# A change to a kernel

A Trainium2 kernel in Tile for eight cores. Each change is traced through the code before it is run; then its result is given, and at the end why.

## The reference

~~~python
import numpy as np
import jax
import jax.numpy as jnp
def _softmax(x, axis=-1):
    return jax.nn.softmax(x, axis=axis)
def _gelu(x):
    return jax.nn.gelu(x, approximate=True)
def _silu(x):
    return jax.nn.silu(x)
def _sigmoid(x):
    return jax.nn.sigmoid(x)
def _layernorm(x, axis=-1, eps=1e-5):
    m = jnp.mean(x, axis=axis, keepdims=True)
    v = jnp.var(x, axis=axis, keepdims=True)
    return (x - m) / jnp.sqrt(v + eps)
def _scatter_add(tgt, idx, src, axis=0):
    return tgt.at[idx].add(src)
def _segment_sum(src, seg, n):
    return jax.ops.segment_sum(src, seg, n)
kernel_name = 'mk_rec_standalone_d1_rec_c916c6'
def setup_float32(seed: int = 0):
    np.random.seed(seed)
    _w = jnp.asarray
    def _rec_inputs():
        import jax
        import jax.numpy as jnp
        _rk = jax.random.key(0)
        r_embedded_features = -0.000611745 + 1.00059 * jax.random.normal(jax.random.fold_in(_rk, 1), (1024, 39, 16), jnp.float32)
        return r_embedded_features
    r_embedded_features = _rec_inputs()
    def _L0_rec_setup():
        import jax, jax.numpy as jnp
        import numpy as np
        B, F0, D = (4096, 39, 16)
        CIN = [128, 128, 128]
        def _cin_layer(X0, Xi, W, b):
            H = W.shape[0]
            F0_, Fi = (X0.shape[1], Xi.shape[1])
            Wr = W.reshape(H, F0_, Fi)
            return jnp.einsum('hjk,bjd,bkd->bhd', Wr, X0, Xi) + b[None, :, None]
        key = jax.random.key(0)
        ks = jax.random.split(key, 4)
        x = jax.random.normal(ks[0], (B, F0, D), dtype=jnp.float32)
        fields = [F0] + CIN
        inp = {'embedded_features': x}
        for i in range(len(CIN)):
            cin = F0 * fields[i]
            cout = fields[i + 1]
            kw = jax.random.fold_in(ks[1], i)
            inp[f'W{i}'] = jax.random.normal(kw, (cout, cin), dtype=jnp.float32) / np.sqrt(cin)
            inp[f'b{i}'] = jnp.zeros((cout,), dtype=jnp.float32)
        return inp
    _L0_rec_all = _L0_rec_setup()
    _L0_rec_in = {k: v for k, v in _L0_rec_all.items() if k in ('W0', 'b0', 'W1', 'b1', 'W2', 'b2', )}
    del _L0_rec_all
    return {
        "r_embedded_features": r_embedded_features,
        "L0_rec_W0": _L0_rec_in["W0"],
        "L0_rec_b0": _L0_rec_in["b0"],
        "L0_rec_W1": _L0_rec_in["W1"],
        "L0_rec_b1": _L0_rec_in["b1"],
        "L0_rec_W2": _L0_rec_in["W2"],
        "L0_rec_b2": _L0_rec_in["b2"],
    }
def reference_float32(r_embedded_features, L0_rec_W0, L0_rec_b0, L0_rec_W1, L0_rec_b1, L0_rec_W2, L0_rec_b2):
    import jax
    import jax.numpy as jnp
    def _L0_rec_ref(embedded_features, W0, b0, W1, b1, W2, b2):
        import jax, jax.numpy as jnp
        import numpy as np
        B, F0, D = (4096, 39, 16)
        CIN = [128, 128, 128]
        def _cin_layer(X0, Xi, W, b):
            H = W.shape[0]
            F0_, Fi = (X0.shape[1], Xi.shape[1])
            Wr = W.reshape(H, F0_, Fi)
            return jnp.einsum('hjk,bjd,bkd->bhd', Wr, X0, Xi) + b[None, :, None]
        X0 = embedded_features
        Ws = [(W0, b0), (W1, b1), (W2, b2)]
        Xi = X0
        res = []
        for W, b in Ws:
            Xi = _cin_layer(X0, Xi, W, b)
            res.append(Xi.sum(axis=2))
        return jnp.concatenate(res, axis=1)
    y = _L0_rec_ref(r_embedded_features, L0_rec_W0, L0_rec_b0, L0_rec_W1, L0_rec_b1, L0_rec_W2, L0_rec_b2)
    return y
_drawn_inputs = setup_float32
def setup_float32(seed=0):
    import zlib
    import numpy as np
    out = dict(_drawn_inputs(seed))
    spreads = {'L0_rec_b0': (0.0, 0.1), 'L0_rec_b1': (0.0, 0.1), 'L0_rec_b2': (0.0, 0.1)}
    factors = {}
    for name, (base, spread) in spreads.items():
        noise = np.random.default_rng([zlib.crc32(name.encode()), seed]).standard_normal(out[name].shape)
        drawn = base * np.exp(spread * noise) if base else spread * noise
        out[name] = jnp.asarray(drawn.astype(out[name].dtype))
    for name, factor in factors.items():
        out[name] = (out[name] * factor).astype(out[name].dtype)
    return out
def setup_inputs():
    return {k: jnp.asarray(v).astype(jnp.bfloat16) for k, v in setup_float32(0).items()}
def reference(**inputs):
    out = reference_float32(**{k: v.astype(jnp.float32) for k, v in inputs.items()})
    return jax.tree.map(lambda v: v.astype(jnp.bfloat16), out)
~~~

## The kernel

This version passes the check below.

~~~python
from contextlib import ExitStack
import concourse.bass as bass
from concourse import mybir
from concourse.masks import make_identity
BF = mybir.dt.bfloat16
F32 = mybir.dt.float32
ACTF = mybir.ActivationFunctionType
MULT = mybir.AluOpType.mult
ADD = mybir.AluOpType.add
ET = mybir.EngineType
AXX = mybir.AxisListType.X
F = 39
D = 16
H = 128
P = 128
NB = [16, 32, 32, 32, 16]
NC = len(NB)
B0 = [sum(NB[:c]) for c in range(NC)]
BL = B0[-1]
PEB = (0, 1, 3, 4)
XR = 59
def input_shard_spec():
    return {"r_embedded_features": (("core_a", "core_b", "hbm"), None, None),
            "L0_rec_W2": (("core_a", "core_b", "hbm"), None)}
def view(ap, dims, off=0, parts=None, p0=0):
    p = ap.ap[0]
    return bass.AP(ap.tensor, ap.offset + p0 * p[0] + off, [[p[0], parts or p[1]]] + [list(x) for x in dims])
def kernel(tc, ins, outs):
    nc = tc.nc
    x0 = ins["r_embedded_features"]
    w0, w1, w2 = (ins["L0_rec_W%d" % i] for i in range(3))
    b0, b1, b2 = (ins["L0_rec_b%d" % i] for i in range(3))
    out = outs[0]
    with (
        tc.tile_pool(name="const", bufs=1) as cst,
        tc.tile_pool(name="zp", bufs=4) as zp,
        tc.tile_pool(name="bp", bufs=2) as bp,
        tc.tile_pool(name="ps", bufs=2, space=bass.MemoryType.PSUM) as ps,
        tc.tile_pool(name="ps1", bufs=1, space=bass.MemoryType.PSUM) as ps1,
        tc.tile_pool(name="dr", bufs=1, space=bass.MemoryType.DRAM) as dr,
        ExitStack() as ms,
    ):
        ms.enter_context(tc.manual_schedule(engines={ET.PE, ET.DVE, ET.Activation, ET.SP, ET.Pool}))
        def ctile(shape, dt, name):
            return cst.tile(shape, dt, name=name)
        wb = ctile([P, 58, F], BF, "wb")
        w1n = bp.tile([P, F * H], BF, name="w1n", tag="wn", bufs=1)
        bb = ctile([P, 3], BF, "bb")
        w0v = w0[:, :].rearrange("h (j k) -> h j k", j=F)
        def load_w1(a, b):
            nc.sync.dma_start(out=w1n[:, a * H:b * H], in_=w1[:, a * H:b * H])
        xt0 = ctile([P, 256], BF, "xt0")
        xt = ctile([F, 2048], BF, "xt")
        xs = dr.tile([XR, 2048], BF, name="xs")
        x0v = x0[:, :, :].rearrange("b j d -> j b d")
        def load_x(dst, r0, r1, ba, bb_):
            nc.sync.dma_start(out=dst[r0:r1, ba * D:bb_ * D].rearrange("p (b d) -> p b d", d=D),
                              in_=x0v[r0 % F:r0 % F + r1 - r0, ba:bb_, :])
        nc.vector.memset(xt0[64:P, :], 0.0)
        load_x(xt0, 0, F, 0, NB[0])
        load_x(xt0, F, 64, 0, NB[0])
        nc.sync.dma_start(out=wb[:, 0:F, :], in_=w0v)
        nc.sync.dma_start(out=wb[:, F:58, :], in_=w0v[:, 0:58 - F, :])
        load_w1(36, 39)
        load_w1(0, 4)
        e1_ = B0[2]
        load_x(xs, 0, F, 0, e1_)
        load_x(xs, F, XR, NB[0], e1_)
        ident = ctile([P, P], BF, "ident")
        make_identity(nc, ident[:])
        load_w1(4, 12)
        for i, b in enumerate((b0, b1, b2)):
            nc.sync.dma_start(out=bb[:, i:i + 1], in_=b[:].unsqueeze(1))
        b1x = ctile([P, H], BF, "b1x")
        b2w = ctile([P, H], BF, "b2w")
        def load_bx(t, bias):
            v = bias[:]
            nc.sync.dma_start(out=t[:], in_=bass.AP(v.tensor, v.offset, [[0, P], [1, H]]))
        load_bx(b1x, b1)
        load_w1(12, 20)
        wz = ctile([P, 512], BF, "wz")
        nc.vector.memset(wz[:], 0.0)
        def warm(k, n=512):
            wp = ps1.tile([P, 512], F32, name="wp", tag="acc1")
            for _ in range(k):
                nc.tensor.matmul(wp[:, 0:n], lhsT=wz[:, 0:P], rhs=wz[:, 0:n], start=True, stop=True)
        warm(5)
        idd = ctile([P, 59], BF, "idd")
        nc.vector.tensor_copy(out=idd[:, 0:F], in_=ident[:, 0:F])
        nc.vector.tensor_copy(out=idd[:, F:59], in_=ident[:, 0:59 - F])
        sel = ctile([P, 8, 3, F], BF, "sel")
        nc.vector.tensor_copy(out=sel[:, 7, :, :], in_=view(ident[:], [[0, 3], [1, F]]))
        nc.vector.tensor_copy(out=sel[:, 0:7, :, :], in_=view(idd[:], [[3, 7], [1, 3], [1, F]]))
        rsel = ctile([P, 4, 4, 32], BF, "rsel")
        mask = ctile([P, 8], F32, "mask")
        mask2 = ctile([P, 2], F32, "mask2")
        xq = ctile([P, 16, 40], BF, "xq")
        e1 = ctile([P, P], BF, "e1")
        e16 = ctile([P, P], BF, "e16")
        bf = ctile([P, 3], F32, "bf")
        b2x = ctile([P, 1], F32, "b2x")
        for r in range(4):
            nc.scalar.copy(out=rsel[:, r, :, :], in_=view(ident[:], [[0, 4], [4, 32]], r))
        nc.gpsimd.memset(xq[:, :, 39:40], 1.0)
        for t, val in ((e1, 1.0), (e16, float(D))):
            nc.gpsimd.memset(t[:], 0.0)
            nc.gpsimd.memset(t[0:1, :], val)
        def small_consts():
            nc.vector.tensor_reduce(out=mask[:], in_=ident[:].rearrange("p (b d) -> p b d", d=D), axis=AXX, op=ADD)
            nc.vector.tensor_reduce(out=mask2[:], in_=mask[:].rearrange("p (q e) -> p e q", e=2), axis=AXX, op=ADD)
            nc.vector.tensor_scalar_mul(out=b2x[:], in0=bf[:, 2:3], scalar1=16.0)
        wa = ctile([P, F, 58], BF, "wa")
        nc.gpsimd.tensor_copy(out=wa[:, :, F:58], in_=wb[:, 0:F, 0:58 - F])
        nc.gpsimd.tensor_copy(out=wa[:, 33:F, 0:F], in_=wb[:, 33:F, :])
        ws = ctile([P, 7, 3, F], BF, "ws")
        w0t = ctile([117, 7, H], BF, "w0t")
        def w0_add(eng, a, b):
            ns = 3 if b < 7 else 2
            eng.tensor_tensor(out=ws[:, a:b, 0:ns, :], in0=view(wa[:], [[3, b - a], [1, ns], [59, F]], 3 * a),
                                    in1=view(wb[:], [[3 * F, b - a], [F, ns], [F + 1, F]], 3 * F * a), op=ADD)
        def w0_tr():
            for a, b in ((0, 4), (4, 7)):
                tpw = ps1.tile([117, b - a, H], BF, name="tpw", tag="res") if a == 0 else \
                    ps.tile([117, b - a, H], BF, name="tpw", tag="t")
                for t in range(a, b):
                    m = 117 if t < 6 else 78
                    nc.tensor.transpose(tpw[0:m, t - a, :], view(ws[:], [[1, m]], t * 117), ident[:])
                if a == 0:
                    nc.scalar.copy(out=w0t[:, 0:4, :], in_=tpw[:])
                else:
                    nc.scalar.copy(out=w0t[:, 4:6, :], in_=tpw[:, 0:2, :])
                    nc.scalar.copy(out=w0t[0:78, 6, :], in_=tpw[0:78, 2, :])
        ar = ctile([117, 2048], BF, "ar")
        xsv = xs[:, :]
        XW = xsv.ap[0][0]
        def xsrc(dims, off):
            return bass.AP(xsv.tensor, xsv.offset + off, [list(x) for x in dims])
        def load_bt(c):
            n, o = NB[c] * D, B0[c] * D
            bt = bp.tile([117, 7, n], BF, name="bt", tag="bt")
            nc.sync.dma_start(out=ar[:, o:o + n], in_=xsrc([[0, 3], [XW, F], [1, n]], o))
            for s in range(3):
                nt = 7 if s < 2 else 6
                nc.sync.dma_start(out=bt[s * F:(s + 1) * F, 0:nt, :], in_=xsrc([[XW, F], [3 * XW, nt], [1, n]], o + s * XW))
            return bt
        def load_xr_nat(c, xr=None):
            n, o = NB[c] * D, B0[c] * D
            xr = xr or bp.tile([P, 12, n], BF, name="xr", tag="xr")
            nc.sync.dma_start(out=xr[:, 9:12, :], in_=xsrc([[0, 128], [XW, 3], [1, n]], o + 36 * XW))
            return xr
        def load_xg(c, xr, g, eng=None):
            n, o = NB[c] * D, B0[c] * D
            (eng or nc.sync).dma_start(out=xr[:, g, :], in_=xsrc([[XW, 4], [0, 32], [1, n]], o + 4 * g * XW))
        def load_xr(c, xr, ga, gb, eng=None):
            n, o = NB[c] * D, B0[c] * D
            for j in range(4):
                (eng or nc.sync).dma_start(out=xr[32 * j:32 * j + 32, ga:gb, :],
                                           in_=xsrc([[0, 32], [4 * XW, gb - ga], [1, n]], o + (4 * ga + j) * XW))
        w1t = ctile([P, F, H], BF, "w1t")
        w2t = ctile([P, F, H], BF, "w2t")
        w2p = ctile([P, 5, H], BF, "w2p")
        w2m = ctile([P, 624], BF, "w2m")
        def w2_load():
            v = w2[:, :]
            nc.sync.dma_start(out=w2p[0:112, :, :], in_=bass.AP(v.tensor, v.offset, [[640, 7], [F * H, 16], [1, 640]]))
            nc.sync.dma_start(out=w2p[112:128, 0:4, :], in_=w2[:, 35 * H:39 * H])
        def w2_share():
            tpw = ps.tile([P, 624], BF, name="tpw3", tag="t")
            for b in range(5):
                m = 128 if b < 4 else 112
                nc.tensor.transpose(tpw[:, b * 128:b * 128 + m], w2p[0:m, b, :], ident[0:m, 0:m])
            nc.scalar.copy(out=w2m[:], in_=tpw[:])
            return gather(w2m[:], 624, "w2g")
        def w2_place(w2g, b):
            na = 8 if b < 4 else 7
            nc.scalar.copy(out=view(w2t[:], [[5 * H, na], [16, 8], [1, 16]], b * H),
                           in_=view(w2g[:], [[16, na], [624, 8], [1, 16]], b * 128))
        def prep_w(dst, i0, srcs, eng=0, defer=None):
            for q in range(0, len(srcs), 8):
                n = min(8, len(srcs) - q)
                tpw = ps.tile([P, 8, H], BF, name="tpw2", tag="t")
                for i in range(n):
                    nc.tensor.transpose(tpw[:, i, :], srcs[q + i], ident[:])
                if defer is not None:
                    defer.append(lambda tpw=tpw, q=q, n=n: (nc.vector.tensor_copy if eng else nc.scalar.copy)(
                        out=dst[:, i0 + q:i0 + q + n, :], in_=tpw[:, 0:n, :]))
                elif eng:
                    nc.vector.tensor_copy(out=dst[:, i0 + q:i0 + q + n, :], in_=tpw[:, 0:n, :])
                else:
                    nc.scalar.copy(out=dst[:, i0 + q:i0 + q + n, :], in_=tpw[:, 0:n, :])
        def w1g(g):
            return [view(w1n[:], [[4, 128]], 4 * g * H + r) for r in range(4)]
        x1 = ctile([P, 2048], BF, "x1")
        def l1_mm(acc, z, m, a, b, last=6):
            for t in range(a, b):
                nc.tensor.matmul(acc[:], lhsT=w0t[0:m, t, :], rhs=z[0:m, t - a, :], start=(t == 0), stop=(t == last))
        def rep_x1(c):
            n, o = NB[c] * D, B0[c] * D
            xk = bp.tile([P, 4, n], BF, name="xk", tag="xk")
            for r in range(4):
                rp = ps.tile([P, n], F32, name="rp", tag="g" if r < 2 else "t")
                nc.tensor.matmul(rp[:], lhsT=view(rsel[:], [[1, 128]], r * 128), rhs=x1[:, o:o + n], start=True, stop=True)
                nc.scalar.copy(out=xk[:, r, :], in_=rp[:])
            return xk
        def x1_evac(c, acc):
            n, o = NB[c] * D, B0[c] * D
            nc.scalar.activation(out=x1[:, o:o + n], in_=acc[:], func=ACTF.Identity, bias=bf[:, 0:1])
        nps = []
        xq_evac = []
        def l1_first():
            n = NB[0] * D
            ap_ = ps.tile([117, n], F32, name="selp", tag="g")
            nc.tensor.matmul(ap_[:], lhsT=view(sel[:], [[1, 117]], 7 * 117), rhs=xt0[:], start=True, stop=True)
            nc.scalar.copy(out=ar[:, 0:n], in_=ap_[:])
            nc.scalar.copy(out=wa[:, 0:33, 0:F], in_=wb[:, 0:33, :])
            for g in range(3):
                load_xg(0, xr[0], g)
            load_w1(20, 28)
            zs = []
            bqs = []
            for q in range(4):
                a, b = 2 * q, min(2 * q + 2, 7)
                m = 117 if b < 7 else 78
                bq = ps.tile([117, 2, n], F32, name="selp", tag=("acc2", "g")[q % 2])
                for t in range(a, b):
                    nc.tensor.matmul(bq[0:m, t - a, :], lhsT=view(sel[:], [[1, m]], t * 117), rhs=xt0[:],
                                     start=True, stop=True)
                bqs.append((bq, m, a, b))
            for q in (0, 1, 3, 2):
                bq, m, a, b = bqs[q]
                if q == 2:
                    nc.vector.memset(view(wb[:], [[F + 1, F]]), 0.0)
                    w0_add(nc.vector, 0, 4)
                    w0_add(nc.vector, 4, 6)
                    w0_add(nc.vector, 6, 7)
                    load_xr(0, xr[0], 3, 9, nc.gpsimd)
                z = ctile([117, 2, n], BF, "z0%d" % q)
                nc.vector.tensor_tensor(out=z[0:m, 0:b - a, :], in0=bq[0:m, 0:b - a, :],
                                        in1=view(ar[:], [[0, b - a], [1, n]], 0, parts=m), op=MULT)
                zs.append((z, m, a, b))
            warm(3)
            prep_w(w1t, 36, [view(w1n[:], [[1, 128]], j * H) for j in (36, 37, 38)])
            late = []
            prep_w(w1t, 0, w1g(0), 1, late)
            w0_tr()
            nc.vector.tensor_copy(out=bf[:], in_=bb[:])
            late.pop()()
            np0 = ps.tile([P, 2, n], F32, name="np0", tag="acc2")
            for i in range(2):
                nc.tensor.matmul(np0[:, i, :], lhsT=view(ident[:], [[0, 128]], 36 + i),
                                 rhs=xt0[:], start=True, stop=True)
            acc = ps1.tile([P, n], F32, name="acc1", tag="acc1")
            for z, m, a, b in zs:
                l1_mm(acc, z, m, a, b, 5)
            x1_evac(0, acc)
            np1 = ps.tile([P, n], F32, name="np1", tag="t")
            nc.tensor.matmul(np1[:], lhsT=view(ident[:], [[0, 128]], 38), rhs=xt0[:], start=True, stop=True)
            prep_w(w1t, 4, w1g(1) + w1g(2), 0, late)
            zn = zp.tile([P, 3, n], BF, name="zs", tag="zs", bufs=4)
            nc.vector.tensor_tensor(out=zn[:, 0:2, :], in0=np0[:], in1=view(x1[:], [[0, 2], [1, n]], 0), op=MULT)
            nc.vector.tensor_tensor(out=zn[:, 2, :], in0=np1[:], in1=x1[:, 0:n], op=MULT)
            xk = bp.tile([P, 4, n], BF, name="xk", tag="xk")
            for h in range(2):
                rp = ps.tile([P, 2, n], F32, name="rp", tag="g")
                for r in range(2):
                    nc.tensor.matmul(rp[:, r, :], lhsT=view(rsel[:], [[1, 128]], (2 * h + r) * 128), rhs=x1[:, 0:n],
                                     start=True, stop=True)
                nc.scalar.copy(out=xk[:, 2 * h:2 * h + 2, :], in_=rp[:])
            late.pop()()
            nps.append(zn)
            return xk
        def l1_z(c, bt, a, b, eng, tag):
            n, o = NB[c] * D, B0[c] * D
            m = 117 if b < 7 else 78
            z = zp.tile([P, b - a, n], BF, name="zl", **tag)
            eng.tensor_tensor(out=z[0:m, :, :], in0=bt[0:m, a:b, :],
                              in1=view(ar[:], [[0, b - a], [1, n]], o, parts=m), op=MULT)
            return z
        def layer1(c, bt, mid=None, z7=None):
            n, o = NB[c] * D, B0[c] * D
            acc = ps1.tile([P, n], F32, name="acc1", tag="acc1")
            for a, b in ((0, 2), (2, 4), (4, 6), (6, 7)) if c == 1 else ((0, 3), (3, 6), (6, 7)):
                m = 117 if b < 7 else 78
                z = z7 if b == 7 and z7 else l1_z(c, bt, a, b, nc.vector, dict(tag="z"))
                l1_mm(acc, z, m, a, b)
            x1_evac(c, acc)
            if c == 1:
                return None
            xd = dr.tile([P, n], BF, name="xd%d" % c)
            nc.sync.dma_start(out=xd[:, :], in_=x1[:, o:o + n])
            if mid:
                mid()
            xk = bp.tile([P, 4, n], BF, name="xk", tag="xk")
            xdv = xd[:, :]
            nc.sync.dma_start(out=xk[:], in_=bass.AP(xdv.tensor, xdv.offset, [[0, 4], [4 * n, 32], [1, 4 * n]]))
            return xk
        x2t = ctile([P, 16, P], BF, "x2t")
        G = ctile([P, 40, P], BF, "G")
        G4 = ctile([P, 40, NB[-1]], BF, "G4")
        def l2_acc(c):
            n, ng = NB[c] * D, NB[c] // 8
            if c == NC - 1:
                accs = [ps.tile([P, H], F32, name="acc2", tag="acc2")[:], ps1.tile([P, H], F32, name="acc2b", tag="acc1")[:]]
                for a in accs:
                    nc.tensor.matmul(a, lhsT=e1[:], rhs=b1x[:], start=True, stop=False)
                return accs
            acc = ps.tile([P, n], F32, name="acc2", tag="acc2")
            if c in PEB:
                nc.tensor.matmul(acc[:], lhsT=e1[:], rhs=view(b1x[:], [[0, ng], [1, H]]), start=True, stop=False)
            return [acc[:, i * H:(i + 1) * H] for i in range(ng)] + [acc[:]]
        def l2_mm(c, acc, k, z, stop, groups=None):
            ng = NB[c] // 8
            for i in groups or range(ng):
                nc.tensor.matmul(acc[i], lhsT=z[:, i * H:(i + 1) * H], rhs=w1t[:, k, :],
                                 start=(c not in PEB and i == 0 and k == 36),
                                 stop=stop and (i == ng - 1 or c == NC - 1))
        def nat_z(c, xr, eng):
            n, o = NB[c] * D, B0[c] * D
            if eng is nc.vector:
                z = zp.tile([P, 3, n], BF, name="zs", tag="zs", bufs=4)
                eng.tensor_tensor(out=z[:], in0=xr[:, 9:12, :], in1=view(x1[:], [[0, 3], [1, n]], o), op=MULT)
            else:
                z = zp.tile([P, 3, n], BF, name="nz", tag="nz", bufs=1)
                for i in range(3):
                    eng.tensor_tensor(out=z[:, i, :], in0=xr[:, 9 + i, :], in1=x1[:, o:o + n], op=MULT)
            return z
        def l2_nat(c, acc, z):
            for i in range(3):
                l2_mm(c, acc, 36 + i, z[:, i, :], False)
        def l2_unit(c, acc, xr, xk, r, ga, gb, last=False):
            n = NB[c] * D
            z = zp.tile([P, gb - ga, n], BF, name="z", tag="z")
            nc.vector.tensor_tensor(out=z[:], in0=xr[:, ga:gb, :], in1=view(xk[:], [[0, gb - ga], [1, n]], r * n), op=MULT)
            if last and c == NC - 1:
                for i in range(NB[c] // 8):
                    for g in range(ga, gb):
                        l2_mm(c, acc, 4 * g + r, z[:, g - ga, :], g == gb - 1, [i])
            else:
                for g in range(ga, gb):
                    l2_mm(c, acc, 4 * g + r, z[:, g - ga, :], last and g == gb - 1)
        def l2_gz(c, xr, xk, g):
            n = NB[c] * D
            z = zp.tile([P, 4, n], BF, name="zs", tag="zs", bufs=4)
            nc.vector.tensor_tensor(out=z[:], in0=xk[:], in1=view(xr[:], [[0, 4], [1, n]], g * n), op=MULT)
            return z
        def l2_g(c, acc, xr, xk, g, last=False, z=None):
            if z is None:
                z = l2_gz(c, xr, xk, g)
            for r in range(4):
                l2_mm(c, acc, 4 * g + r, z[:, r, :], last and r == 3)
        def l2_end(c, acc):
            t0 = B0[c] // 8
            if c not in PEB:
                nt = NB[c] // 8
                raw = zp.tile([P, nt, H], F32, name="raw", tag="raw", bufs=1)
                nc.scalar.copy(out=raw[:], in_=acc[-1].rearrange("p (t k) -> p t k", k=H))
                nc.gpsimd.tensor_tensor(out=x2t[:, t0:t0 + nt, :], in0=raw[:], in1=view(b1x[:], [[0, nt], [1, H]]), op=ADD)
            elif c < NC - 1:
                nc.scalar.copy(out=x2t[:, t0:t0 + NB[c] // 8, :], in_=acc[-1])
            else:
                for i in range(NB[c] // 8):
                    nc.scalar.copy(out=x2t[:, t0 + i, :], in_=acc[i])
        bd = ctile([P, 16, 2, 40], BF, "bd")
        def prep_bd_x():
            tpx = ps1.tile([P, 16, 40], BF, name="tpx", tag="res")
            for t in range(16):
                nc.tensor.transpose(tpx[:, t, 0:F], xt[0:F, t * 128:(t + 1) * 128], ident[0:F, 0:F])
            return lambda: nc.scalar.copy(out=xq[:, :, 0:F], in_=tpx[:, :, 0:F])
        def prep_bd(a, b_):
            for b in range(a, b_):
                nc.scalar.activation(out=bd[:, :, b, :], in_=xq[:], func=ACTF.Copy, scale=mask2[:, b:b + 1])
        def gram_g(c):
            nt, t0 = NB[c] // 8, B0[c] // 8
            gps = [ps.tile([P, nt, 2, 40], F32, name="gp", tag=("g", "t")[i % 2]) for i in range(4)]
            for t in range(nt):
                for i in range(4):
                    nc.tensor.matmul(gps[i][:, t, :, :], lhsT=x2t[32 * i:32 * i + 32, t0 + t, :],
                                     rhs=bd[32 * i:32 * i + 32, t0 + t, :, :], start=True, stop=True)
            for i in range(4):
                dst = view(G[:], [[8, nt], [1, 2], [P, 40]], B0[c] + 2 * i)
                if c == NC - 1:
                    dst = view(G4[:], [[8, nt], [1, 2], [NB[c], 40]], 2 * i)
                if c == NC - 1 and i % 2 == 1 or c == NC - 2 and i == 3:
                    pend.append((dst, gps[i]))
                else:
                    nc.scalar.copy(out=dst, in_=gps[i][:])
        pend = []
        def flush():
            for dst, gp in pend:
                nc.vector.tensor_copy(out=dst, in_=gp[:])
            pend.clear()
        r0s = ctile([P, P], BF, "r0s")
        r0t = ctile([P, 48, D - 2], F32, "r0t")
        def r0_sum(a, b):
            v = x1[:, a * D:b * D].rearrange("p (b d) -> p b d", d=D)
            w = D // 2
            while w:
                t = r0s[:, a:b].unsqueeze(2) if w == 1 else r0t[:, 0:b - a, D - 2 * w:D - w]
                nc.gpsimd.tensor_tensor(out=t, in0=v[:, :, 0:w], in1=v[:, :, w:2 * w], op=ADD)
                v, w = t, w // 2
        def gather(src, w, name):
            every = ctile([src.shape[0], 8, w], BF, name)
            with tc.collective(replica_groups=[list(range(8))], shared_outs=[every[:]], sems=1) as cc:
                (recv,) = cc.sems
                inc = cc.remote_dma_broadcast_einops(every[:], src, remote_sem=recv, repeat="R p f -> S p R f")
                cc.wait_inc(recv, inc, acquire=[every[:]])
            return every
        outv = out[:, :].rearrange("(r b) h -> b r h", r=8)
        xr = {0: bp.tile([P, 12, NB[0] * D], BF, name="xr", tag="xr")}
        xk = {0: l1_first()}
        bt = load_bt(1)
        load_w1(28, 36)
        xr[1] = bp.tile([P, 12, NB[1] * D], BF, name="xr", tag="xr")
        load_x(xs, 0, F, e1_, B0[3])
        load_x(xs, F, XR, e1_, B0[3])
        load_xr(1, xr[1], 0, 6)
        load_xr(1, xr[1], 6, 9)
        load_xr_nat(1, xr[1])
        acc = l2_acc(0)
        for i in range(3):
            l2_mm(0, acc, 36 + i, nps[0][:, i, :], False)
        prep_w(w1t, 12, w1g(3) + w1g(4))
        l2_g(0, acc, xr[0], xk[0], 0)
        l2_g(0, acc, xr[0], xk[0], 1)
        l2_g(0, acc, xr[0], xk[0], 2)
        l2_g(0, acc, xr[0], xk[0], 3)
        prep_w(w1t, 20, w1g(5) + w1g(6))
        l2_g(0, acc, xr[0], xk[0], 4)
        prep_w(w1t, 28, w1g(7) + w1g(8))
        z5 = l2_gz(0, xr[0], xk[0], 5)
        layer1(1, bt)
        bts = {2: load_bt(2)}
        load_x(xs, 0, F, B0[3], P)
        load_x(xs, F, XR, B0[3], P)
        l2_g(0, acc, xr[0], xk[0], 5, z=z5)
        l2_g(0, acc, xr[0], xk[0], 6)
        xk[1] = rep_x1(1)
        l2_g(0, acc, xr[0], xk[0], 7)
        l2_g(0, acc, xr[0], xk[0], 8, True)
        small_consts()
        l2_end(0, acc)
        prev = acc
        nc.scalar.dma_start(out=xt[:], in_=xs[0:F, :])
        nc.gpsimd.memset(G[:, :, BL:P], 0.0)
        for c in range(1, NC):
            acc = l2_acc(c)
            def unit(u):
                if c <= 2 or c == 3 and u == 0:
                    l2_unit(c, acc, xr[c], xk[c], u, 0, 5)
                    l2_unit(c, acc, xr[c], xk[c], u, 5, 9, u == 3)
                else:
                    l2_unit(c, acc, xr[c], xk[c], u, 0, 9, u == 3)
            if c == NC - 1:
                rb = ctile([P, 2, H], BF, "rb")
            elif c == 1:
                nz1 = nat_z(c, xr[c], nc.gpsimd)
            if c + 1 < NC:
                z7 = l1_z(c + 1, bts[c + 1], 6, 7, nc.gpsimd, dict(tag="z7", bufs=1))
            if c > 1:
                if c - 1 not in PEB:
                    l2_end(c - 1, prev)
                l2_nat(c, acc, nz)
            if c + 1 < NC:
                xr[c + 1] = load_xr_nat(c + 1)
                load_xr(c + 1, xr[c + 1], 0, 9)
            def mid():
                if c + 2 < NC:
                    bts[c + 2] = load_bt(c + 2)
            if c == 1:
                for ga in (0, 3, 6):
                    l2_unit(c, acc, xr[c], xk[c], 0, ga, ga + 3)
                l2_unit(c, acc, xr[c], xk[c], 1, 0, 3)
                l2_unit(c, acc, xr[c], xk[c], 1, 3, 6)
            if c + 1 < NC:
                xk[c + 1] = layer1(c + 1, bts[c + 1], mid, z7)
                if c == 1:
                    w2_load()
                    load_bx(b2w, b2)
            if c + 1 < NC:
                r0_sum(B0[c] if c > 1 else 0, B0[c + 1])
                nz = nat_z(c + 1, xr[c + 1], nc.gpsimd)
                if c == 3:
                    r0_sum(BL, P)
            if c > 1:
                unit(0)
                if c - 1 in PEB:
                    l2_end(c - 1, prev)
            if c == 1:
                l2_nat(c, acc, nz1)
                l2_unit(c, acc, xr[c], xk[c], 1, 6, 9)
            if c > 1:
                gram_g(c - 1)
                unit(1)
            flush()
            if c == 2:
                pass
            if c == 3:
                pass
            if c == NC - 1:
                r0p = ps.tile([P, H], BF, name="r0p", tag="g")
                nc.tensor.transpose(r0p[:], r0s[:], ident[:])
                r0 = ctile([P, H], BF, "r0")
                nc.scalar.copy(out=r0[:], in_=r0p[:])
                ea = gather(r0[:], H, "ea")
                nc.sync.dma_start(out=outv[:, :, 0:H], in_=ea[:])
                r2p = ps1.tile([P, 2, H], F32, name="r2p", tag="res")
                nc.tensor.matmul(r2p[:, 0, :], lhsT=G[:, 39, :], rhs=ident[:], start=True, stop=True)
                nc.tensor.matmul(r2p[:, 1, :], lhsT=e16[:], rhs=b2w[:], start=True, stop=False)
                def r2_mm(a, b):
                    for j in range(a, b):
                        nc.tensor.matmul(r2p[:, 1, :], lhsT=G[:, j, :], rhs=w2t[:, j, :], start=False, stop=(j == F - 1))
                r2_mm(0, F)
                nc.scalar.copy(out=rb[0:BL], in_=r2p[0:BL])
                eb = gather(rb[0:BL].rearrange("p l h -> p (l h)"), 2 * H, "eb")
                nc.sync.dma_start(out=outv[0:BL, :, H:3 * H], in_=eb[0:BL, :, :])
            unit(2)
            if c == 1:
                prep_bd_x()()
                prep_bd(0, 2)
            if c == NC - 2:
                for b in range(5):
                    w2_place(w2g, b)
            if c < NC - 1:
                unit(3)
                if c == 1:
                    gram_g(0)
                if c == 2:
                    w2g = w2_share()
            else:
                l2_unit(c, acc, xr[c], xk[c], 3, 0, 9, True)
                l2_end(c, acc)
            prev = acc
        nc.scalar.dma_start(out=xt[:], in_=xs[0:F, :])
        nc.gpsimd.memset(G[:, :, BL:P], 0.0)
        c = NC - 1
        gram_g(c)
        flush()
        nb = NB[c]
        rp = ps.tile([P, nb], F32, name="rl", tag="acc2")
        for j in range(F):
            nc.tensor.matmul(rp[:], lhsT=w2t[:, j, :], rhs=G4[:, j, :], start=(j == 0), stop=(j == F - 1))
        rc = ctile([P, nb], BF, "rc")
        nc.scalar.activation(out=rc[:], in_=rp[:], func=ACTF.Identity, bias=b2x[:])
        fp = ps.tile([nb, 2, H], BF, name="fp", tag="t")
        nc.tensor.transpose(fp[:, 0, :], G4[:, 39, :], ident[:])
        nc.tensor.transpose(fp[:, 1, :], rc[:], ident[:])
        rl = ctile([nb, 2, H], BF, "rl2")
        nc.scalar.copy(out=rl[:], in_=fp[:])
        ec = gather(rl[:].rearrange("p l h -> p (l h)"), 2 * H, "ec")
        nc.sync.dma_start(out=outv[BL:P, :, H:3 * H], in_=ec[:])
~~~

## The check

Each version is built for the chip and then run in the instruction-level simulator with its race detector on. The run must end, and the outputs must be finite and agree with the reference within bounds. A version can fail by a data race, a semaphore race, a deadlock, NaN or inf, wrong values, a read of memory that it has not written, or a refusal by the build. The simulator fills memory that was never written with NaN and refuses most reads of bytes that still belong to an earlier tile. Tile gives a tile its slot at its first write; tiles of one tag take their slots in the order in which the code first writes them, while other ready work may be reordered; a deadlock over slots is found when the kernel is built. The race detector takes semaphore waits and drains, with what follows from them, as order. Queue order serves between TensorE's matmuls and transposes, except in the row-tile case below; on another engine it does not order a compute instruction's write after an earlier compute instruction's read, whatever the distance. It also counts as data races, when nothing orders them, two engines on one PSUM bank and 32-partition quadrant, reads included; two matmuls from different row tiles of one tiling mode into one bank and quadrant; and two Pool instructions in which different Q7 cores both read or both write the same 16 partitions, the cores being counted from each operand's start partition. A wait on an engine's compute instruction covers its earlier compute instructions. Most reads of SBUF or PSUM bytes last written under another tensor's name are refused, padding included.

## Change 1, to the kernel above

~~~diff
--- before.py
+++ after.py
@@ -50,7 +50,6 @@
         def load_w1(a, b):
             nc.sync.dma_start(out=w1n[:, a * H:b * H], in_=w1[:, a * H:b * H])
         xt0 = ctile([P, 256], BF, "xt0")
-        xt = ctile([F, 2048], BF, "xt")
         xs = dr.tile([XR, 2048], BF, name="xs")
         x0v = x0[:, :, :].rearrange("b j d -> j b d")
         def load_x(dst, r0, r1, ba, bb_):
@@ -94,14 +93,13 @@
         rsel = ctile([P, 4, 4, 32], BF, "rsel")
         mask = ctile([P, 8], F32, "mask")
         mask2 = ctile([P, 2], F32, "mask2")
-        xq = ctile([P, 16, 40], BF, "xq")
+        xq = ctile([P, 16, 48], BF, "xq")
         e1 = ctile([P, P], BF, "e1")
         e16 = ctile([P, P], BF, "e16")
         bf = ctile([P, 3], F32, "bf")
         b2x = ctile([P, 1], F32, "b2x")
         for r in range(4):
             nc.scalar.copy(out=rsel[:, r, :, :], in_=view(ident[:], [[0, 4], [4, 32]], r))
-        nc.gpsimd.memset(xq[:, :, 39:40], 1.0)
         for t, val in ((e1, 1.0), (e16, float(D))):
             nc.gpsimd.memset(t[:], 0.0)
             nc.gpsimd.memset(t[0:1, :], val)
@@ -206,7 +204,6 @@
             n, o = NB[c] * D, B0[c] * D
             nc.scalar.activation(out=x1[:, o:o + n], in_=acc[:], func=ACTF.Identity, bias=bf[:, 0:1])
         nps = []
-        xq_evac = []
         def l1_first():
             n = NB[0] * D
             ap_ = ps.tile([117, n], F32, name="selp", tag="g")
@@ -361,14 +358,9 @@
                 for i in range(NB[c] // 8):
                     nc.scalar.copy(out=x2t[:, t0 + i, :], in_=acc[i])
         bd = ctile([P, 16, 2, 40], BF, "bd")
-        def prep_bd_x():
-            tpx = ps1.tile([P, 16, 40], BF, name="tpx", tag="res")
-            for t in range(16):
-                nc.tensor.transpose(tpx[:, t, 0:F], xt[0:F, t * 128:(t + 1) * 128], ident[0:F, 0:F])
-            return lambda: nc.scalar.copy(out=xq[:, :, 0:F], in_=tpx[:, :, 0:F])
         def prep_bd(a, b_):
             for b in range(a, b_):
-                nc.scalar.activation(out=bd[:, :, b, :], in_=xq[:], func=ACTF.Copy, scale=mask2[:, b:b + 1])
+                nc.scalar.activation(out=bd[:, :, b, :], in_=xq[:, :, 0:40], func=ACTF.Copy, scale=mask2[:, b:b + 1])
         def gram_g(c):
             nt, t0 = NB[c] // 8, B0[c] // 8
             gps = [ps.tile([P, nt, 2, 40], F32, name="gp", tag=("g", "t")[i % 2]) for i in range(4)]
@@ -430,6 +422,7 @@
         z5 = l2_gz(0, xr[0], xk[0], 5)
         layer1(1, bt)
         bts = {2: load_bt(2)}
+        load_x(xs, F, 48, 0, NB[0])
         load_x(xs, 0, F, B0[3], P)
         load_x(xs, F, XR, B0[3], P)
         l2_g(0, acc, xr[0], xk[0], 5, z=z5)
@@ -440,7 +433,7 @@
         small_consts()
         l2_end(0, acc)
         prev = acc
-        nc.scalar.dma_start(out=xt[:], in_=xs[0:F, :])
+        nc.scalar.dma_start_transpose(out=xq[:], in_=xs[0:48, :])
         nc.gpsimd.memset(G[:, :, BL:P], 0.0)
         for c in range(1, NC):
             acc = l2_acc(c)
@@ -515,7 +508,7 @@
                 nc.sync.dma_start(out=outv[0:BL, :, H:3 * H], in_=eb[0:BL, :, :])
             unit(2)
             if c == 1:
-                prep_bd_x()()
+                nc.gpsimd.memset(xq[:, :, 39:40], 1.0)
                 prep_bd(0, 2)
             if c == NC - 2:
                 for b in range(5):
@@ -530,7 +523,7 @@
                 l2_unit(c, acc, xr[c], xk[c], 3, 0, 9, True)
                 l2_end(c, acc)
             prev = acc
-        nc.scalar.dma_start(out=xt[:], in_=xs[0:F, :])
+        nc.scalar.dma_start_transpose(out=xq[:], in_=xs[0:48, :])
         nc.gpsimd.memset(G[:, :, BL:P], 0.0)
         c = NC - 1
         gram_g(c)
~~~

### Trace

1. Hunks in order.
 - `xt` ([39, 2048] bf16, 4096 B per partition) goes.
 - `xq` grows from [P,16,40] to [P,16,48], that is 1280 to 1536 B per partition; its early Pool memset of column 39 goes.
 - The unused list `xq_evac` goes.
 - `prep_bd_x` goes: 16 PE transposes into PSUM tag "res" and a ScalarE copy. `prep_bd` now reads `xq[:, :, 0:40]`.
 - New SP DMA `load_x(xs, F, 48, 0, NB[0])` fills DRAM rows 39..47, columns 0..255.
 - Both `nc.scalar.dma_start(out=xt[:] ...)` become `nc.scalar.dma_start_transpose(out=xq[:], in_=xs[0:48, :])`.
 - The call `prep_bd_x()()` becomes a Pool memset of column 39.

2. Leftover names. `xt` had three users: the two scalar DMAs and `prep_bd_x`. All are replaced. `xt0` is another tile. `xq_evac` had no user, and the only call of `prep_bd_x` is gone. SBUF shrinks by 4096 − 256 = 3840 B per partition, so space is no concern.

3. Is every byte of `xs[0:48, :]` written before the first transpose? Batches are split 16, 32, 32, 32, 16; B0 = 0, 16, 48, 80, 112; `e1_` = 48, P = 128.
 - Rows 0..38: `load_x(xs, 0, F, 0, e1_)` gives columns 0..767, `load_x(xs, 0, F, e1_, B0[3])` 768..1279, `load_x(xs, 0, F, B0[3], P)` 1280..2047. Complete.
 - Rows 39..58: `load_x(xs, F, XR, NB[0], e1_)` gives 256..767, then 768..1279 and 1280..2047. Columns 0..255 were missing, which would have been NaN at rows 39..47.
 - The new `load_x(xs, F, 48, 0, NB[0])` has r0 = 39, r1 = 48; source rows are `r0 % F` = 0 up to 0 + 9, batches 0..15, destination [9, 256]. It fills exactly rows 39..47, columns 0..255. Rows 48..58 there stay unwritten, and the transpose stops at 48.
 All loads precede the transpose in the code, and Tile derives the RAW waits on the DRAM tile. The hole is closed by that line.

4. Does the new load disturb an earlier reader? Chunk 0 reads of `xs` are `load_xg(0, ...)` and `load_xr(0, xr[0], 3, 9, nc.gpsimd)`, with rows at most 4*8+3 = 35. Chunk 1 reads start at column 256. Nothing read rows 39..47 of columns 0..255, so no value changes. If Tile adds a cautious wait, it points at earlier instructions only, so no cycle arises.

5. Is the transpose legal? The Trainium skill's DMA page asks for HWDGE, an SBUF destination, a 2-byte dtype, a partition count that is a multiple of 16 and 32-byte SBUF alignment. Issue is from ScalarE's queue, destination `xq`, dtype bf16, 48 = 3*16 rows, 2048 = 16*128 columns. The destination step per block is 48*2 = 96 B = 3*32, whereas the former 40 would have given 80 B. `xq`'s start follows from tile padding; the printed lines do not contradict alignment. A 39-row source would have missed the row rule, hence 48.

6. Does the layout come out as consumers expect? Before, `tpx[p, t, j]` was `xt[j, t*128 + p]`. The destination is [128, 16, 48] for a source [48, 2048]: partition p, block t, row j, with columns split into 16 blocks of 128 in order. This gives `xq[p, t, j] = xs[j, 128t + p]` for j < 39, the same values. The Trainium skill does not state how a three-dimensional destination is enumerated for a source wider than 128; block-major over 128 columns is the reading that fits this shape. A residual risk of refusal or of another ordering stays here.

7. Column 39. The transpose writes `xs[39, :]`, a copy of field 0, into column 39. Leaving the early memset would have lost the ones. Now `nc.gpsimd.memset(xq[:, :, 39:40], 1.0)` is written after the transpose and just before `prep_bd(0, 2)`. Same tile, overlapping bytes: WAW makes Pool wait for the DMA's completion, and RAW makes ScalarE wait for Pool. Both `prep_bd` trips (b = 0 and 1) read [P,16,40] into `bd[:, :, b, :]`, also [P,16,40]. Columns 40..47 hold finite copies and are not read.

8. `mask2` is written in `small_consts()`, ahead of the loop, so the scale operand is ready. `gram_g(0)` follows `prep_bd` at c = 1 after `unit(3)`, so `bd` is written first.

9. The removed PE block. It used "res", one slot. First writer is now `tpw` in `w0_tr`, then `r2p` at c = 4. `tpw` is released after its single ScalarE copy of four blocks; the release wait of `r2p` attaches to it. `r2p[:, 0, :]` and `[:, 1, :]` are both started afresh with start=True. Removing the middle tenant leaves no reader behind.

10. Can ScalarE stall in a cycle? The transpose sits on its queue after `l2_end(0, acc)` and waits for SP loads of `xs`. SP entries before those loads include `load_bt(2)` and earlier loads, whose slots (tags "bt", "xr", bufs 2) are fresh: bt 1 and 2, xr 0 and 1. The `xr[2]` load, which needs a release, comes later. No SP instruction needed here waits on later ScalarE work. The replaced copy had the same reads. At c = 1 Pool's new memset sits after `nz1`, `z7`, `r0_sum` and `nat_z`; these need x1 and loads issued earlier, none needs `bd`.

11. Transposes against other streams. Both are on ScalarE's queue, so no second transposing stream exists. Remote sends come from `gather`: w2g at c = 2, ea and eb at c = 4, ec at the end. Tile serializes transposes against remote-DMA sends: the w2g send follows the first transpose, the second transpose follows eb, and ec follows the second. These edges all run forward in code order, so no deadlock. Whether writes arriving from a faster core are covered by that local order is left open; the skill describes a chip hang when a cycle closes, and gathers write `every` tiles, not `xq`.

12. The trailing transpose overwrites `xq` after its last reader, `prep_bd` at c = 1. The WAR is waited for by Tile. All its source bytes are written. `gram_g(4)` reads `bd`, not `xq`, so column 39 being field 0 again does no harm.

13. Weighing. No fault was found; the two places that had to change with the transpose (the unfilled corner of `xs` and the ones column) are both handled. The riskiest access is the transpose into `xq[:]`, with 48 rows and 96 B blocks fitting the constraints; the fill `load_x(xs, F, 48, 0, NB[0])` closes its NaN risk. Remaining doubt is the builder's view of the 3-D destination. The forecast is a pass.

Verdict before the run: it passes the check (chance of passing: 73 in 100).

### Result

The version passed the check.

## Why change 1 passed

A near version produced NaN or inf:

~~~text
concourse.bass_interp.WorkerFailure: Worker process crashed during simulation: 1 (exit code 1), 2 (exit code 1), 3 (exit code 1), 4 (exit code 1), 5 (exit code 1), 6 (exit code 1), 7 (exit code 1), 8 (exit code 1)
Worker 1 raised bass_rust.NonfiniteError: xs_117 has 2304 nan elements, 2.34375%
(The other workers' errors are in this exception's `raised`, and on stderr.)
~~~

From that version to this one:

~~~diff
--- before.py
+++ after.py
@@ -423,4 +423,5 @@
         layer1(1, bt)
         bts = {2: load_bt(2)}
+        load_x(xs, F, 48, 0, NB[0])
         load_x(xs, 0, F, B0[3], P)
         load_x(xs, F, XR, B0[3], P)
~~~

The riskiest access is `nc.scalar.dma_start_transpose(out=xq[:], in_=xs[0:48, :])`. F is 39, but the Trainium skill's DMA page wants a partition count in multiples of 16, so the source takes 48 rows and reaches nine rows beyond the fields.

Rows 0..38 are filled in all 2048 columns by the loads over batches 0..47, 48..79 and 80..127. Rows 39..47 get columns 256..2047 from the `load_x(xs, F, XR, ...)` calls, the first of which starts at `NB[0]` = 16, column 256. Columns 0..255 of those nine rows are written only by `load_x(xs, F, 48, 0, NB[0])`: r1 - r0 = 9 rows, 16*16 = 256 columns.

The near version lacks exactly that line. Its message, "xs_117 has 2304 nan elements, 2.34375%", fits: 9*256 = 2304, and 2304 of 48*2048 = 98304 is 2.34375%. The total of 98304, not 59*2048, points at a 48-row read of `xs`. The message names no instruction; likely it is the first transpose, since the one after the loop reads the same rows later.

The deciding rule is the check's: memory never written holds NaN, and reading it as a DMA's source, as `xs` is here, stops the run. Tile's dependency tracking orders the new load before the transposes that read it.

The trace in hindsight. The forecast was right. Step 3 decided it: it worked out the block of rows 39..47, columns 0..255, said it would have been NaN, and closed it with the added load; the near version's 2304 elements are that block.

One sentence is false: step 10 says that the replaced copy had the same reads. That copy read `xs[0:F, :]`, 39 rows, while the transpose reads 48, and the nine added rows hold the near version's fault. Step 3 had counted them, so the forecast did not suffer.

Step 5 took the alignment of `xq`'s start from tile padding, and step 6 guessed the block-major order of the 3-D destination. The pass settles both for the build and the simulator only. Step 10 leaves out one wait: `nat_z` for chunk 2 also needs the single "nz" slot, freed by `l2_nat(c, acc, nz1)`; that closes no cycle. The doubt in step 11 about remote writes arriving during a transpose on a chip is not run.

To carry over. When a load becomes a DMA transpose whose row count is rounded up to a multiple of 16, check that the extra source rows are written in every column, chunk by chunk, before the transpose reads them.
